# Building the edge records: centred node indices, with the source-row rounding and the first weight half moved from the vector engine to the scalar engine

A Trainium2 kernel in raw Bass, reviewed for correctness before it was run.

## The reference

~~~python
import numpy as np
import jax
import jax.numpy as jnp
def _softmax(x, axis=-1):
    return jax.nn.softmax(x, axis=axis)
def _gelu(x):
    return jax.nn.gelu(x, approximate=True)
def _silu(x):
    return jax.nn.silu(x)
def _sigmoid(x):
    return jax.nn.sigmoid(x)
def _layernorm(x, axis=-1, eps=1e-05):
    m = jnp.mean(x, axis=axis, keepdims=True)
    v = jnp.var(x, axis=axis, keepdims=True)
    return (x - m) / jnp.sqrt(v + eps)
def _scatter_add(tgt, idx, src, axis=0):
    return tgt.at[idx].add(src)
def _segment_sum(src, seg, n):
    return jax.ops.segment_sum(src, seg, n)
kernel_name = 'mk_gnn_resnorm_d4_gnn_r32_fb7b30'
def setup_inputs(seed: int=0):
    np.random.seed(seed)
    _w = jnp.asarray
    def _rec_inputs():
        import jax
        import jax.numpy as jnp
        _gk = jax.random.key(seed)
        x = -0.000202 + 1 * jax.random.normal(jax.random.fold_in(_gk, 1), (3125, 128), jnp.float32)
        _s = jax.random.randint(jax.random.fold_in(_gk, 2), (50000,), 0, 3125, jnp.int32)
        _d = jax.random.randint(jax.random.fold_in(_gk, 3), (50000,), 0, 3125, jnp.int32)
        _loop = jnp.arange(3125, dtype=jnp.int32)
        src = jnp.concatenate([_s, _d, _loop])
        dst = jnp.concatenate([_d, _s, _loop])
        _o = jnp.argsort(dst, stable=True)
        src = src[_o]
        dst = dst[_o]
        edge_attr_6 = 0.00011001 + 1.00018 * jax.random.normal(jax.random.fold_in(_gk, 12), (103125, 6), jnp.float32)
        edge_weight = jax.random.uniform(jax.random.fold_in(_gk, 15), (103125,), jnp.float32, 0.0, 0.999998)
        return (x, src, dst, edge_attr_6, edge_weight)
    x, src, dst, edge_attr_6, edge_weight = _rec_inputs()
    def _L0_gnn_setup():
        import jax, jax.numpy as jnp
        import numpy as np
        N_NODES = 50000
        N_EDGES = 25000
        D_IN = 128
        D_OUT = 128
        key = jax.random.key(seed)
        ks = jax.random.split(key, 8)
        x = jax.random.normal(ks[0], (N_NODES, D_IN), dtype=jnp.float32)
        edge_index = jax.random.randint(ks[1], (2, N_EDGES), 0, N_NODES, dtype=jnp.int64)
        s = 1.0 / np.sqrt(D_IN)
        so = 1.0 / np.sqrt(D_OUT)
        W1 = jax.random.uniform(ks[2], (D_IN, D_OUT), jnp.float32, -s, s)
        b1 = jax.random.uniform(ks[3], (D_OUT,), jnp.float32, -s, s)
        W2 = jax.random.uniform(ks[4], (D_OUT, D_OUT), jnp.float32, -so, so)
        b2 = jax.random.uniform(ks[5], (D_OUT,), jnp.float32, -so, so)
        Wres = jax.random.uniform(ks[6], (D_IN, D_OUT), jnp.float32, -s, s)
        bres = jax.random.uniform(ks[7], (D_OUT,), jnp.float32, -s, s)
        return {'x': x, 'edge_index': edge_index, 'W1': W1, 'b1': b1, 'W2': W2, 'b2': b2, 'Wres': Wres, 'bres': bres}
    _L0_gnn_all = _L0_gnn_setup()
    _L0_gnn_in = {k: v for k, v in _L0_gnn_all.items() if k in ('W1', 'b1', 'W2', 'b2', 'Wres', 'bres')}
    del _L0_gnn_all
    def _L1_gnn_setup():
        import jax, jax.numpy as jnp
        import numpy as np
        N_NODES = 3125
        N_EDGES = 50000
        D = 128
        def mean_agg(x, src, dst, n):
            s = jax.ops.segment_sum(x[src], dst, num_segments=n)
            deg = jax.ops.segment_sum(jnp.ones(src.shape[0], x.dtype), dst, num_segments=n)
            return s / jnp.maximum(deg, 1.0)[:, None]
        def gin_layer(x, Wa, ba, Wb, bb):
            h = x @ Wa.T + ba
            h = h @ Wb.T + bb
            return jax.nn.relu(h)
        key = jax.random.key(seed)
        ks = jax.random.split(key, 8)
        sc = 1.0 / np.sqrt(D)
        return {'features': jax.random.normal(ks[0], (N_NODES, D), jnp.float32), 'src': jax.random.randint(ks[1], (N_EDGES,), 0, N_NODES, jnp.int32), 'dst': jax.random.randint(ks[2], (N_EDGES,), 0, N_NODES, jnp.int32), 'W1a': jax.random.normal(ks[3], (D, D), jnp.float32) * sc, 'b1a': jnp.zeros((D,), jnp.float32), 'W1b': jax.random.normal(ks[4], (D, D), jnp.float32) * sc, 'b1b': jnp.zeros((D,), jnp.float32), 'W2a': jax.random.normal(ks[5], (D, D), jnp.float32) * sc, 'b2a': jnp.zeros((D,), jnp.float32), 'W2b': jax.random.normal(ks[6], (D, D), jnp.float32) * sc, 'b2b': jnp.zeros((D,), jnp.float32)}
    _L1_gnn_all = _L1_gnn_setup()
    _L1_gnn_in = {k: v for k, v in _L1_gnn_all.items() if k in ('W1a', 'b1a', 'W1b', 'b1b', 'W2a', 'b2a', 'W2b', 'b2b')}
    del _L1_gnn_all
    def _L2_gnn_setup():
        import jax, jax.numpy as jnp
        import numpy as np
        N, D, E = (50000, 128, 25000)
        NUM_ITERS = 4
        EPS = 0.1
        GAMMA = 0.1
        key = jax.random.key(seed)
        k1, k2, k3, k4, k5, k6 = jax.random.split(key, 6)
        x = jax.random.normal(k1, (N, D), dtype=jnp.float32)
        edge_index = jax.random.randint(k2, (2, E), 0, N, dtype=jnp.int64)
        edge_weight = jax.random.uniform(k3, (E,), dtype=jnp.float32)
        W = jax.random.normal(k4, (D, D), dtype=jnp.float32) * 0.05
        bias = jax.random.normal(k5, (D,), dtype=jnp.float32) * 0.05
        W_phi = jax.random.normal(k6, (D, D), dtype=jnp.float32) * 0.05
        return {'x': x, 'edge_index': edge_index, 'edge_weight': edge_weight, 'W': W, 'bias': bias, 'W_phi': W_phi}
    _L2_gnn_all = _L2_gnn_setup()
    _L2_gnn_in = {k: v for k, v in _L2_gnn_all.items() if k in ('W', 'bias', 'W_phi')}
    del _L2_gnn_all
    def _L3_gnn_setup():
        import jax, jax.numpy as jnp
        import numpy as np
        N_NODES = 50000
        N_EDGES = 25000
        IN_F = 128
        OUT_F = 128
        EDGE_F = 6
        key = jax.random.key(seed)
        k1, k2, k3, k4, k5, k6, k7 = jax.random.split(key, 7)
        nodeFeatures = jax.random.normal(k1, (N_NODES, IN_F), dtype=jnp.float32)
        edgeIndex = jax.random.randint(k2, (N_EDGES, 2), 0, N_NODES, dtype=jnp.int64)
        edgeFeatures = jax.random.normal(k3, (N_EDGES, EDGE_F), dtype=jnp.float32)
        lim_n = 1.0 / np.sqrt(IN_F)
        lim_e = 1.0 / np.sqrt(EDGE_F)
        W = jax.random.uniform(k4, (IN_F, OUT_F), minval=-lim_n, maxval=lim_n, dtype=jnp.float32)
        b = jax.random.uniform(k5, (OUT_F,), minval=-lim_n, maxval=lim_n, dtype=jnp.float32)
        We = jax.random.uniform(k6, (EDGE_F, OUT_F), minval=-lim_e, maxval=lim_e, dtype=jnp.float32)
        be = jax.random.uniform(k7, (OUT_F,), minval=-lim_e, maxval=lim_e, dtype=jnp.float32)
        return {'nodeFeatures': nodeFeatures, 'edgeIndex': edgeIndex, 'edgeFeatures': edgeFeatures, 'W': W, 'b': b, 'We': We, 'be': be}
    _L3_gnn_all = _L3_gnn_setup()
    _L3_gnn_in = {k: v for k, v in _L3_gnn_all.items() if k in ('W', 'b', 'We', 'be')}
    del _L3_gnn_all
    return {'x': x, 'src': src, 'dst': dst, 'edge_attr_6': edge_attr_6, 'edge_weight': edge_weight, 'L0_gnn_W1': _L0_gnn_in['W1'], 'L0_gnn_b1': _L0_gnn_in['b1'], 'L0_gnn_W2': _L0_gnn_in['W2'], 'L0_gnn_b2': _L0_gnn_in['b2'], 'L0_gnn_Wres': _L0_gnn_in['Wres'], 'L0_gnn_bres': _L0_gnn_in['bres'], 'L1_gnn_W1a': _L1_gnn_in['W1a'], 'L1_gnn_b1a': _L1_gnn_in['b1a'], 'L1_gnn_W1b': _L1_gnn_in['W1b'], 'L1_gnn_b1b': _L1_gnn_in['b1b'], 'L1_gnn_W2a': _L1_gnn_in['W2a'], 'L1_gnn_b2a': _L1_gnn_in['b2a'], 'L1_gnn_W2b': _L1_gnn_in['W2b'], 'L1_gnn_b2b': _L1_gnn_in['b2b'], 'L2_gnn_W': _L2_gnn_in['W'], 'L2_gnn_bias': _L2_gnn_in['bias'], 'L2_gnn_W_phi': _L2_gnn_in['W_phi'], 'L3_gnn_W': _L3_gnn_in['W'], 'L3_gnn_b': _L3_gnn_in['b'], 'L3_gnn_We': _L3_gnn_in['We'], 'L3_gnn_be': _L3_gnn_in['be']}
def reference(x, src, dst, edge_attr_6, edge_weight, L0_gnn_W1, L0_gnn_b1, L0_gnn_W2, L0_gnn_b2, L0_gnn_Wres, L0_gnn_bres, L1_gnn_W1a, L1_gnn_b1a, L1_gnn_W1b, L1_gnn_b1b, L1_gnn_W2a, L1_gnn_b2a, L1_gnn_W2b, L1_gnn_b2b, L2_gnn_W, L2_gnn_bias, L2_gnn_W_phi, L3_gnn_W, L3_gnn_b, L3_gnn_We, L3_gnn_be):
    import jax
    import jax.numpy as jnp
    def _L0_gnn_ref(x, edge_index, W1, b1, W2, b2, Wres, bres):
        import jax, jax.numpy as jnp
        import numpy as np
        N_NODES = 50000
        N_EDGES = 25000
        D_IN = 128
        D_OUT = 128
        src = edge_index[0]
        dst = edge_index[1]
        agg = jax.ops.segment_sum(x[src], dst, num_segments=x.shape[0])
        h = x + agg
        h = jnp.maximum(h @ W1 + b1, 0.0) @ W2 + b2
        res = x @ Wres + bres
        return res + h
    def _L1_gnn_ref(features, src, dst, W1a, b1a, W1b, b1b, W2a, b2a, W2b, b2b):
        import jax, jax.numpy as jnp
        import numpy as np
        N_NODES = 3125
        N_EDGES = 50000
        D = 128
        def mean_agg(x, src, dst, n):
            s = jax.ops.segment_sum(x[src], dst, num_segments=n)
            deg = jax.ops.segment_sum(jnp.ones(src.shape[0], x.dtype), dst, num_segments=n)
            return s / jnp.maximum(deg, 1.0)[:, None]
        def gin_layer(x, Wa, ba, Wb, bb):
            h = x @ Wa.T + ba
            h = h @ Wb.T + bb
            return jax.nn.relu(h)
        n = features.shape[0]
        h = features + mean_agg(features, src, dst, n)
        h = gin_layer(h, W1a, b1a, W1b, b1b)
        h = jax.nn.relu(h)
        h2 = h + mean_agg(h, src, dst, n)
        out = gin_layer(h2, W2a, b2a, W2b, b2b)
        return out
    def _L2_gnn_ref(x, edge_index, edge_weight, W, bias, W_phi):
        import jax, jax.numpy as jnp
        import numpy as np
        N, D, E = (50000, 128, 25000)
        NUM_ITERS = 4
        EPS = 0.1
        GAMMA = 0.1
        n, d = x.shape
        src, dst = (edge_index[0], edge_index[1])
        A = W - W.T - GAMMA * jnp.eye(d, dtype=W.dtype)
        deg = jnp.zeros((n,), dtype=x.dtype).at[dst].add(edge_weight) + 1.0
        dinv = jax.lax.rsqrt(deg)
        norm = dinv[src] * dinv[dst] * edge_weight
        self_norm = dinv * dinv
        def step(xc, _):
            h = xc @ W_phi.T
            neigh = jnp.zeros_like(h).at[dst].add(norm[:, None] * h[src])
            neigh = neigh + self_norm[:, None] * h
            conv = xc @ A.T + neigh + bias
            return (xc + EPS * jnp.tanh(conv), None)
        out, _ = jax.lax.scan(step, x, None, length=NUM_ITERS)
        return out
    def _L3_gnn_ref(nodeFeatures, edgeIndex, edgeFeatures, W, b, We, be):
        import jax, jax.numpy as jnp
        import numpy as np
        N_NODES = 50000
        N_EDGES = 25000
        IN_F = 128
        OUT_F = 128
        EDGE_F = 6
        transformed = nodeFeatures @ W + b
        edgeMsg = edgeFeatures @ We + be
        src = edgeIndex[:, 0]
        dst = edgeIndex[:, 1]
        messages = transformed[src] + edgeMsg
        aggregated = jax.ops.segment_sum(messages, dst, num_segments=nodeFeatures.shape[0])
        return jax.nn.relu(aggregated)
    edge_index = jnp.stack([src, dst])
    edge_index_t = jnp.stack([src, dst], axis=1)
    x = _layernorm(x + _L0_gnn_ref(x, edge_index, L0_gnn_W1, L0_gnn_b1, L0_gnn_W2, L0_gnn_b2, L0_gnn_Wres, L0_gnn_bres), axis=-1)
    x = _layernorm(x + _L1_gnn_ref(x, src, dst, L1_gnn_W1a, L1_gnn_b1a, L1_gnn_W1b, L1_gnn_b1b, L1_gnn_W2a, L1_gnn_b2a, L1_gnn_W2b, L1_gnn_b2b), axis=-1)
    x = _layernorm(x + _L2_gnn_ref(x, edge_index, edge_weight, L2_gnn_W, L2_gnn_bias, L2_gnn_W_phi), axis=-1)
    x = _layernorm(x + _L3_gnn_ref(x, edge_index_t, edge_attr_6, L3_gnn_W, L3_gnn_b, L3_gnn_We, L3_gnn_be), axis=-1)
    return x
_drawn_inputs = setup_inputs
def setup_inputs(seed=0):
    import zlib
    import numpy as np
    out = dict(_drawn_inputs(seed))
    spreads = {'L1_gnn_b1a': (0.0, 0.1),
     'L1_gnn_b1b': (0.0, 0.1),
     'L1_gnn_b2a': (0.0, 0.1),
     'L1_gnn_b2b': (0.0, 0.1)}
    factors = {'edge_weight': 8.0, 'L0_gnn_b1': 4.302, 'L2_gnn_bias': 6.26}
    for name, (base, spread) in spreads.items():
        noise = np.random.default_rng([zlib.crc32(name.encode()), seed]).standard_normal(out[name].shape)
        drawn = base * np.exp(spread * noise) if base else spread * noise
        out[name] = jnp.asarray(drawn.astype(out[name].dtype))
    for name, factor in factors.items():
        out[name] = (out[name] * factor).astype(out[name].dtype)
    return out
~~~

## The kernel before

This version passed the check below.

Parts that the change does not touch are left out, as marked.

~~~python
from contextlib import ExitStack
import concourse.bass as bass
from concourse import mybir
F32 = mybir.dt.float32
F16 = mybir.dt.float16
BF16 = mybir.dt.bfloat16
I32 = mybir.dt.int32
U32 = mybir.dt.uint32
ALU = mybir.AluOpType
ACT = mybir.ActivationFunctionType
AX = mybir.AxisListType.X
NODES = 3125
EDGES = 103125
D = 128
NP = 125
NC = NODES // NP
SLOTS = 64
PAIRS = (NC + 1) // 2
BT4 = 5
BLOCK = 256
WIN = BT4 * BLOCK
NBLK = BT4 * -(-(EDGES + SLOTS) // WIN)
FIND = 8
FINDS = -(-NC // FIND)
EP = NBLK * BLOCK
FE = 8
BATCH = 128 // FE
LO = NC + 1
UNITS = 15
SLOTS3 = 3
UNIT_AT = tuple(25 * (u // 3) + (0, 9, 17)[u % 3] for u in range(UNITS)) + (NP,)
UNITS_TO = (4, 8, 12, UNITS)
STEP_AT = tuple(UNIT_AT[u] for u in (0,) + UNITS_TO)
STEPS = len(STEP_AT) - 1
HALF_AT = STEP_AT[::2]
SUM_BANK = 7
GRP = 4
GROUP_AT = (0, 4, 8, 12, 16, 20, 23, NC)
GROUPS = len(GROUP_AT) - 1
GCOL = GRP * NP
REC_AT = (0, 3, 6, 11, 16, 21, NC)
RECS = len(REC_AT) - 1
KCH = 5
W_KS = ((0, 12), (12, NC))
ROUNDS = 8
S8_REST = FE * (NC - BATCH)
EPS_LN = 1e-5
GAMMA = 0.1
EPS_STEP = 0.1
WEIGHT_MAX = 1000.0
X_MAX = 60.0
X_SCALE = 1024.0
L1_MAX = 1.0
TILES = EP // 128
ORDERED = -(-EDGES // 128)
ROUND_MAGIC = 1.5 * 2 ** 23
def chunks_of(g):
    return GROUP_AT[g + 1] - GROUP_AT[g]
def groups_to(k):
    return sum(a < k for a in GROUP_AT[:-1])
def recs_to(k):
    return sum(a < k for a in REC_AT[:-1])
def layer_of(r):
    return [0, 1, 1, 2, 2, 2, 2, 3][r]
def build_program(nc, x, edge_pairs, edge_w, dst_blocks, edge_feats, w, out):
    ctx = ExitStack()
    with ctx:
        def sb(name, shape, dt=F32):
            return ctx.enter_context(nc.sbuf_tensor(name, shape, dt))
        def sem(name):
            return ctx.enter_context(nc.semaphore(name))
        count_mats = nc.dram_tensor("count_mats", (PAIRS, 2, 128, NC * NP), F16).ap()
        weight_mats = nc.dram_tensor("weight_mats", (PAIRS, 2, 128, NC * NP), F32).ap()
        inv_row = nc.dram_tensor("inv_row", (NC, NP), F32).ap()
        table = nc.dram_tensor("edge_table", (EP, 3), F32).ap()
        ps = ctx.enter_context(nc.psum_tensor("ps", [128, 8, 512], F32))
        ident = sb("ident", [128, 128])
        ident16 = sb("ident16", [128, 128], F16)
        x_buf = sb("x_buf", [128, 84 + PAIRS * 2 * NP])
        Xn = x_buf[0:NP, 0:NC * D].rearrange("p (c f) -> p c f", f=D)
        sum0 = x_buf[:, 84:84 + PAIRS * 2 * NP]
        XT = sb("XT", [D, NODES])
        parts_even = sb("parts_even", [NP, 2, NC, D], F16)
        S8 = sb("S8", [NP, NC, FE])
        dinv = sb("dinv", [NP, NC])
        degr = sb("degr", [NP, NC])
        dval = sb("dval", [128, FINDS * FIND])
        eps_col = sb("eps_col", [128, 1])
        one_col = sb("one_col", [128, 1])
        inv_n = sb("inv_n", [NP, NC])
        self_hi = sb("self_hi", [NP, NC])
        self_lo = sb("self_lo", [NP, NC])
        Wn = {k: sb("sb_" + k, [D, D]) for k in ("L0_W1", "L0_W2", "L0_Wres", "L3_W")}
        WT = {k: sb("sbT_" + k, [D, D]) for k in ("L1_W1b", "L1_W2b", "L2_W", "L2_Wphi")}
        RAW = ("L1_W1a", "L1_W2a") + tuple(WT)
        L1_W = [sb(f"L1_W{i + 1}", [D, D]) for i in range(2)]
        W8 = sb("W8", [FE, D])
        be_row = sb("be_row", [1, D])
        W8_rep = sb("W8_rep", [128, D])
        eights = sb("eights", [FE, 128])
        own_chunk = sb("own_chunk", [128, BATCH])
        bcol = sb("bcol", [D, 3])
        brow = sb("brow", [128, 5, D])
# ... lines 104 to 115 left out
        ARENA = 155520
# ... lines 117 to 133 left out
        blk_ones = at(82064, NBLK // BT4, [1], F16)
        node_no = at(75000, NBLK // BT4, [128], F16)
        before = at(17000, NBLK // BT4, [BT4, 128], F16)
        win_i = at(20000, 128, [WIN], I32)
        win = at(26000, 128, [WIN + FINDS * FIND])
        found = at(32000, 128, [FINDS, FIND], U32)
        t_rows = at(51200, 128, [TILES, 3])
        t_pairs = at(61056, 128, [TILES, 2], I32)
        t_w = at(36000, 128, [TILES])
        sdw = at(54000, 128, [NC, SLOTS, 3])
        w_slots = at(0, NP, [NC, SLOTS])
        rec = [at(40000 + 3328 * i, NP, [NC + 1, SLOTS], F16) for i in range(4)]
        hiR, loR, w1R, w2R = rec
        cntR = at(100000, NP, [NC, SLOTS])
        REC_MAX = max(z - a for a, z in zip(REC_AT, REC_AT[1:]))
        hi32 = at(106400, NP, [REC_MAX, SLOTS - 1])
        lo32 = at(111400, NP, [REC_MAX, SLOTS - 1])
        raw_w = at(108280, D, [len(RAW), D])
        here = at(88000, 128, [ORDERED], I32)
        after = at(91232, 128, [ORDERED], I32)
        STG_C = NC * 2 * NP
        stg_all = at(0, 128, [2, STG_C // 2 + STG_C])
        stg_c = [at(37500 * i, 128, [2, NC, NP], F16) for i in range(2)]
        stg_w = [at(37500 * i + 12500, 128, [2, NC, NP]) for i in range(2)]
        STEP_MAX = max(z - a for a, z in zip(STEP_AT, STEP_AT[1:]))
        hot_hi = [at(75000 + 8704 * i, 128, [STEP_MAX, 128], F16) for i in range(2)]
        HALF_MAX = max(z - a for a, z in zip(HALF_AT, HALF_AT[1:]))
        hot_lo = [at(92408 + 10452 * i, 128, [3, HALF_MAX, LO], F16) for i in range(2)]
        iota_hi = at(114000, 128, [128], F16)
        iota_lo = at(114256, 128, [LO], F16)
        code_base = at(114700, 128, [1])
# ... lines 165 to 171 left out
        RING = 4
# ... lines 173 to 177 left out
        Y = [at(108000 + 2048 * i, NP, [GRP, D]) for i in range(2)]
        Z = [at(112096 + 2048 * i, NP, [GRP, D]) for i in range(2)]
# ... lines 180 to 195 left out
        h_dram = nc.dram_tensor("h_rows", (NODES, D), F32).ap()
# ... lines 197 to 218 left out
        s8_ps = sem("s8_ps")
        s8_ok = sem("s8_ok")
        node_no_ok = sem("node_no_ok")
        before_ok = sem("before_ok")
        table_in = sem("table_in")
        table_ok = sem("table_ok")
        table_out = sem("table_out")
        rec_ok = sem("rec_ok")
        col_ps = sem("col_ps")
        col_ok = sem("col_ok")
        wt_ps = sem("wt_ps")
        wt_ok = sem("wt_ok")
        wt_copied = sem("wt_copied")
        ident_ok = sem("ident_ok")
        fold_copied = sem("fold_copied")
        fold_ps = sem("fold_ps")
        inv_out = sem("inv_out")
        inv_in = sem("inv_in")
        deg_ok = sem("deg_ok")
        sq_ok = sem("sq_ok")
        xt_ps = sem("xt_ps")
        xt0_ok = sem("xt0_ok")
        parts0_ok = sem("parts0_ok")
        round_ok = sem("round_ok")
        iotas = sem("iotas")
        dve_chain = sem("dve_chain")
        eq_ok = sem("eq_ok")
        hots_ok = sem("hots_ok")
        sums_ok = sem("sums_ok")
        counts_out = sem("counts_out")
        weights_out = sem("weights_out")
# ... lines 250 to 291 left out
        SUMS_PAD = 8
        OUT_PAD = 4
# ... lines 294 to 302 left out
        def _(sp):
            sp.dma_start(blk_first, dst_blocks[:, 0:1].rearrange("(p a) o -> p (a o)", a=BT4),
                         allow_slow_non_contiguous=True).then_inc(first_in, 16)
            sp.dma_start(t_pairs, edge_pairs.rearrange("(p t) c -> p t c", t=TILES)).then_inc(table_in, 16)
            sp.dma_start(t_w, edge_w.rearrange("(p t) -> p t", t=TILES)).then_inc(table_in, 16)
            sp.wait_ge(table_ok, 1)
            sp.dma_start(table.rearrange("(p t) c -> p t c", t=TILES), t_rows).then_inc(table_out, 16)
            sp.wait_ge(win_in, 16)
            flat = dst_blocks.rearrange("a b -> (a b)")
# ... lines 312 to 338 left out
            def fast_loads():
# ... lines 340 to 364 left out
                for i, (r, g, m) in enumerate(items):
# ... lines 366 to 369 left out
                    if layer_of(r) == 2:
                        a, z = (NP * k for k in W_KS[m])
                        sp.dma_start(ring_w[i % RING][:, 0:n, :, :].rearrange("p c k n -> p c (k n)"),
                                     weight_mats.rearrange("a j p n -> (a j) p n")[cs, :, a:z].rearrange("c p n -> p c n")).then_inc(slot_in[i % RING], 16)
                    else:
                        sp.dma_start(ring_c[i % RING][:, 0:n, :, :].rearrange("p c k n -> p c (k n)"),
                                     count_mats.rearrange("a j p n -> (a j) p n")[cs].rearrange("c p n -> p c n")).then_inc(slot_in[i % RING], 16)
                stores()
            by_mode(sp, fast_loads, general)
        @block.gpsimd
        def _(pool):
            nc.gpsimd.iota(node_no, [[NC, 128]], base=-(NODES // 2), channel_multiplier=0,
                           allow_small_or_imprecise_dtypes=True)
            nc.gpsimd.memset(blk_ones, 1.0).then_inc(node_no_ok, 1)
            nc.gpsimd.memset(ident[:, :], 0.0)
            nc.gpsimd.memset(eps_col[:, :], EPS_LN)
            nc.gpsimd.memset(one_col[:, :], 1.0)
            nc.gpsimd.iota(dval[:, :], [[1, FINDS * FIND]], base=0, channel_multiplier=NC,
                           allow_small_or_imprecise_dtypes=True)
            nc.gpsimd.iota(win[:, WIN:], [[1, FINDS * FIND]], base=0, channel_multiplier=NC,
                           allow_small_or_imprecise_dtypes=True)
            nc.gpsimd.iota(self_hi[:, :], [[0, NC]], base=0, channel_multiplier=1,
                           allow_small_or_imprecise_dtypes=True)
            nc.gpsimd.iota(self_lo[:, :], [[1, NC]], base=1, channel_multiplier=0,
                           allow_small_or_imprecise_dtypes=True)
            nc.gpsimd.memset(W8[:, :], 0.0).then_inc(consts, 1)
            pool.wait_ge(consts, 1)
            nc.gpsimd.affine_select(out=ident[:, :], in_=ident[:, :], compare_op=ALU.not_equal, fill=1.0,
                                    base=0, pattern=[[-1, 128]], channel_multiplier=1).then_inc(consts, 1)
            pool.wait_ge(blk_ok, 1)
            nc.gpsimd.indirect_dma_start(win_i, None, dst_blocks.rearrange("(a b) c -> a (b c)", b=BT4),
                                         bass.IndirectOffsetOnAxis(win_ati[:, :], 1)).then_inc(win_in, 16)
            table_v = table.rearrange("(a b) t -> a (b t)", b=SLOTS)
            pool.wait_ge(table_out, 16)
            for c in range(NC):
                if c % FIND == 0:
                    pool.wait_ge(ptr_ok, c // FIND + 1)
                nc.gpsimd.indirect_dma_start(sdw[:, c].rearrange("p s t -> p (s t)"), None, table_v,
                                             bass.IndirectOffsetOnAxis(ptr3[:, c:c + 1], 1)).then_inc(sd_in[recs_to(c + 1) - 1], 16)
            nc.gpsimd.iota(slot_no, [[1, SLOTS]], base=0, channel_multiplier=0,
                           allow_small_or_imprecise_dtypes=True)
            nc.gpsimd.iota(iota_hi, [[1, 128]], base=0, channel_multiplier=0,
                           allow_small_or_imprecise_dtypes=True)
            nc.gpsimd.iota(iota_lo, [[1, LO]], base=0, channel_multiplier=0,
                           allow_small_or_imprecise_dtypes=True).then_inc(iotas, 1)
            def general():
                nc.gpsimd.iota(g_node, [[1, NC], [NC, NP]], base=0, channel_multiplier=0,
                               allow_small_or_imprecise_dtypes=True)
                nc.gpsimd.memset(g_zero, 0.0).then_inc(g_consts, 1)
                pool.wait_ge(g_in, 32)
                for r in range(ROUNDS):
# ... lines 421 to 424 left out
                    with pool.Fori(0, TILES // 2) as i:
                        for j in range(2):
                            tile = TILES * r + 2 * i + j
                            pool.wait_ge(g_used, tile + TILES + 1)
                            nc.gpsimd.tensor_copy(g_idx[j], g_pairs[:, bass.ds(2 * i + j, 1), 0]).then_inc(g_idx_ok, 1)
                            pool.wait_ge(g_idx_ok, tile + 1)
                            pool.sem_inc(g_idx_seen, 1)
# ... lines 432 to 439 left out
                                                 bass.IndirectOffsetOnAxis(ptr8[:, c:c + 1], 1)).then_inc(attrs_in[c % 3], 16)
            by_mode(pool, fast, general)
        @block.vector
        def _(dve):
            v = nc.vector
            chain = [0]
            def link(ins):
                ins.then_inc(dve_chain, 1)
                chain[0] += 1
                dve.wait_ge(dve_chain, chain[0])
            dve.wait_ge(first_in, 16)
            link(v.tensor_scalar(blk_firstf, blk_first, -float(NODES // 2), None, ALU.add))
            dve.wait_ge(node_no_ok, 1)
            for a in range(BT4):
                v.tensor_scalar(before[:, a], node_no, blk_firstf[:, a:a + 1], None, ALU.is_gt).then_inc(before_ok, 1)
            d_c = dval[0:NP, 0:NC].unsqueeze(2)
            dve.wait_ge(first_ps, 1)
            link(v.tensor_scalar(win_at[:, :], ps[:, 0, 0:1], -1.0, 0.0, ALU.add, ALU.max))
            link(v.tensor_scalar(win_at[:, :], win_at[:, :], float(NBLK - BT4), float(BLOCK), ALU.min, ALU.mult))
            v.tensor_copy(win_ati[:, :], win_at[:, :]).then_inc(blk_ok, 1)
            dve.wait_ge(table_in, 32)
            v.tensor_copy(t_rows[:, :, 0:2], t_pairs)
            v.tensor_copy(t_rows[:, :, 2], t_w).then_inc(table_ok, 1)
            link(v.memset(flags[:, :], 0.0))
            link(v.tensor_reduce(flags[:, 2:3], t_w, AX, ALU.max, apply_absolute_value=True))
            v.tensor_scalar(flags[:, 2:3], flags[:, 2:3], WEIGHT_MAX, None, ALU.is_gt)
            dve.wait_ge(consts, 2)
            v.tensor_copy(ident16[:, :], ident[:, :]).then_inc(ident_ok, 1)
            v.tensor_copy(eights[:, :].rearrange("p (c f) -> p c f", f=FE),
                          ident[0:FE, 0:FE].unsqueeze(1).to_broadcast([FE, BATCH, FE]))
            v.tensor_reduce(own_chunk[:, :], ident[:, :].rearrange("p (c f) -> p c f", f=FE), AX, ALU.add)
            v.memset(stats[:, :, :, :], 0.0)
            v.memset(l1_max, 0.0)
            dve.wait_ge(win_in, 16)
            link(v.tensor_copy(win[:, 0:WIN], win_i))
            for i in range(FINDS):
                cs = slice(FIND * i, min(FIND * i + FIND, NC))
                n = cs.stop - cs.start
                link(v.max_index(found[:, i, :], dval[:, FIND * i:FIND * i + FIND], win))
                link(v.tensor_scalar(ptrf[:, cs], found[:, i, 0:n], win_at[:, :], float(EP - SLOTS), ALU.add, ALU.min))
                v.tensor_scalar(ptr3[:, cs], ptrf[:, cs], 3.0, None, ALU.mult)
                v.tensor_scalar(ptr8[:, cs], ptrf[:, cs], float(FE), None, ALU.mult).then_inc(ptr_ok, 1)
            dve.wait_ge(order_in, 32)
            link(v.tensor_tensor(after, after, here, ALU.subtract))
# ... lines 484 to 487 left out
            dve.wait_ge(table_out, 16)
            v.memset(code_base, -1.0)
            for r_ in rec:
                v.memset(r_[:, NC, :], 0.0)
            v.tensor_copy(hiR[:, 0:NC, last], self_hi[:, :])
            v.tensor_copy(loR[:, 0:NC, last], self_lo[:, :])
            v.memset(w1R[:, 0:NC, last], 1.0)
            v.memset(w2R[:, 0:NC, last], 0.0)
            def records(i):
                cs, n = slice(REC_AT[i], REC_AT[i + 1]), REC_AT[i + 1] - REC_AT[i]
                dve.wait_ge(sd_in[i], 16 * n)
                source, weight = sdw[0:NP, cs, 0:last, 0], sdw[0:NP, cs, :, 2]
                hi, lo, w1, w2 = (r_[:, cs, 0:last] for r_ in rec)
                cnt, wm = cntR[:, cs, :], w_slots[:, cs, :]
                v.tensor_tensor(cnt, sdw[0:NP, cs, :, 1], d_c[:, cs].to_broadcast([NP, n, SLOTS]), ALU.is_equal)
                link(v.tensor_scalar(hi32[:, 0:n, :], source, 1.0 / NC, -0.5 + 0.5 / NC, ALU.mult, ALU.add))
                v.tensor_tensor(wm, weight, cnt, ALU.mult)
                link(v.tensor_scalar(hi, hi32[:, 0:n, :], ROUND_MAGIC, -ROUND_MAGIC, ALU.add, ALU.add))
                v.tensor_copy(w1, wm[:, :, 0:last])
                link(v.scalar_tensor_tensor(lo32[:, 0:n, :], hi, -float(NC), source, ALU.mult, ALU.add))
                v.tensor_reduce(S8[:, cs, 0], cnt, AX, ALU.add)
                v.scalar_tensor_tensor(lo, lo32[:, 0:n, :], 1.0, cnt[:, :, 0:last], ALU.add, ALU.mult)
                v.tensor_tensor(w2, wm[:, :, 0:last], w1, ALU.subtract).then_inc(rec_ok, 1)
                link(v.tensor_reduce(S8[:, cs, 1], wm, AX, ALU.add))
            records(0)
            records(1)
            dve.wait_ge(x_in, 32)
            link(v.tensor_reduce(flags[0:NP, 4:5], Xn[:, :, :].rearrange("p c f -> p (c f)"), AX, ALU.max,
                                 apply_absolute_value=True))
            v.tensor_scalar(flags[0:NP, 4:5], flags[0:NP, 4:5], X_MAX, None, ALU.is_gt)
            records(2)
            dve.wait_ge(round_ok, 1)
            v.scalar_tensor_tensor(parts_even[:, 1], Xn[:, :, :], X_SCALE, parts_even[:, 0], ALU.mult,
                                   ALU.subtract).then_inc(parts0_ok, 1)
            records(3)
            dve.wait_ge(w_in, 16 * 21)
            v.tensor_tensor(W8[0:1, :], W8[0:1, :], be_row[:, :], ALU.add).then_inc(w8_in, 1)
            for i, k in enumerate(("L1_W1a", "L1_W1b", "L1_W2a", "L1_W2b")):
                v.tensor_reduce(l1_max[:, i:i + 1], raw_w[:, RAW.index(k), :], AX, ALU.max, apply_absolute_value=True)
            v.tensor_reduce(l1_max[:, 4:5], bcol[:, 1:3], AX, ALU.max, apply_absolute_value=True)
            link(v.tensor_reduce(l1_max[0:1, 5:6], brow[0:1, 2, :], AX, ALU.max, apply_absolute_value=True))
# ... lines 529 to 540 left out
            v.tensor_tensor(brow[0:NP, 2:4, :], brow[0:NP, 2:4, :],
                            ps[0:NP, 5, 2 * D:4 * D].rearrange("p (i f) -> p i f", f=D), ALU.add).then_inc(wt_ok, 1)
            dve.wait_ge(w8_ps, 1)
            v.tensor_copy(W8_rep[:, :], ps[:, SUM_BANK, 0:D]).then_inc(w8_ok, 1)
            records(5)
            link(v.tensor_reduce(flags[0:NP, 1:2], cntR[:, 0:NC, last], AX, ALU.max))
            v.tensor_reduce(flags[:, 0:1], flags[:, :], AX, ALU.max).then_inc(flag_ok, 1)
            def degrees():
                link(v.tensor_scalar(inv_n[:, :], S8[:, :, 0], 1.0, None, ALU.max))
                link(v.reciprocal(inv_n[:, :], inv_n[:, :]))
                v.tensor_scalar(degr[:, :], S8[:, :, 1], 1.0, None, ALU.add).then_inc(deg_ok, 1)
            degrees()
            dve.wait_ge(flag_ps, 1)
# ... lines 554 to 595 left out
            def split(r, g, n, src, general):
# ... lines 597 to 604 left out
                link(v.tensor_copy(to[:, 0, cs, :], src))
                v.tensor_tensor(to[:, 1, cs, :], src, to[:, 0, cs, :], ALU.subtract).then_inc(parts_ready, 1)
            def scaled(r, g, n, src, z, scale, general):
                if general:
                    link(v.tensor_tensor(z, src, scale, ALU.mult))
                    split(r, g, n, z, True)
                else:
                    v.tensor_tensor(rows32(r + 1)[:, GROUP_AT[g]:GROUP_AT[g] + n, :], src, scale, ALU.mult).then_inc(parts_ready, 1)
            def first_sum(q, general):
                r, g = divmod(q, GROUPS)
# ... lines 615 to 633 left out
                if layer_of(r) == 0:
                    v.tensor_tensor(t1, xt, pa, ALU.add).then_inc(t1_ready, 1)
                elif layer_of(r) == 1:
                    inv = inv_deg[:, g, 0:n]
# ... lines 638 to 640 left out
                    link(v.tensor_tensor(t1, pa, inv, ALU.mult))
                    v.tensor_tensor(t1, t1, xt, ALU.add).then_inc(t1_ready, 1)
                elif layer_of(r) == 3 and not general:
                    dve.wait_ge(xt_ready, GROUPS * (r - 1) + g + 1)
                    v.tensor_tensor(t1, pa, xt, ALU.subtract).then_inc(t1_ready, 1)
                else:
                    v.tensor_copy(t1, pa).then_inc(t1_ready, 1)
            def finish(q, general):
# ... lines 649 to 654 left out
                scale = dinv[:, cs].unsqueeze(2).to_broadcast([NP, n, D])
                def bias(k):
                    return brow[0:NP, k:k + 1, :].to_broadcast([NP, n, D])
                dve.wait_ge(s2_done, q + 1)
                if r == 0:
                    v.tensor_tensor(y, pc, bias(0), ALU.add).then_inc(s2_read, 1)
                    dve.wait_ge(s2_read, q + 1)
                    layer_norm(xn, y, i, n).then_inc(v_ready, 1)
                    dve.wait_ge(v_ready, q + 1)
                    split(r, g, n, xn, general)
                elif r == 1:
                    if g >= 2:
                        dve.wait_ge(s3_done, q - 1)
                    v.tensor_tensor(y, pc, bias(2), ALU.add).then_inc(s2_read, 1)
                    dve.wait_ge(s2_read, q + 1)
                    v.tensor_scalar(y, y, 0.0, None, ALU.max).then_inc(v_ready, 1)
                    dve.wait_ge(v_ready, q + 1)
                    split(r, g, n, y, general)
                elif r == 2:
                    dve.wait_ge(s3_done, q - 1)
                    v.tensor_tensor(y, pc, bias(3), ALU.add).then_inc(s2_read, 1)
                    dve.wait_ge(s2_read, q + 1)
                    link(v.scalar_tensor_tensor(y, y, 0.0, xn, ALU.max, ALU.add))
# ... lines 678 to 681 left out
                elif layer_of(r) == 2:
                    cn = Cn[:, cs, :]
                    link(v.tensor_tensor(y, pb, scale, ALU.mult))
                    v.tensor_tensor(y, y, pc, ALU.add).then_inc(s2_read, 1)
                    dve.wait_ge(s2_read, q + 1)
                    v.tensor_tensor(y, y, bias(4), ALU.add).then_inc(pre_tanh, 1)
                    dve.wait_ge(tanh_ok, q - 3 * GROUPS + 1)
                    if r < 6:
                        v.scalar_tensor_tensor(cn, z, EPS_STEP, cn, ALU.mult, ALU.add).then_inc(v_ready, 1)
                        dve.wait_ge(v_ready, q + 1)
                        scaled(r, g, n, cn, z, scale, general)
# ... lines 693 to 698 left out
                else:
                    v.scalar_tensor_tensor(y, pc, 0.0, xn, ALU.max, ALU.add).then_inc(s2_read, 1)
                    dve.wait_ge(s2_read, q + 1)
                    if g >= 2:
                        dve.wait_ge(y_out[g % 2], 16 * (g // 2))
                    layer_norm(z, y, i, n).then_inc(y_ready, 1)
            def moments_0(g):
# ... lines 706 to 708 left out
                dve.wait_ge(s2_done, g + 1)
                v.tensor_tensor(y, pc, brow[0:NP, 0:1, :].to_broadcast([NP, n, D]), ALU.add).then_inc(s2_read, 1)
                dve.wait_ge(s2_read, g + 1)
                for c in range(n):
# ... lines 713 to 718 left out
            def scales_0(g):
# ... lines 720 to 722 left out
                v.scalar_tensor_tensor(shift[:, i, 0:n], mv[:, i, 0:n, 0], -1.0, rstd[:, i, 0:n],
                                       ALU.mult, ALU.mult).then_inc(scale_ready, 1)
            def rest_0(g):
                cs = slice(GROUP_AT[g], GROUP_AT[g + 1])
                dve.wait_ge(hi_ok, g + 1)
                v.tensor_tensor(parts(1)[:, 1, cs, :], Xn[:, cs, :], parts(1)[:, 0, cs, :], ALU.subtract).then_inc(parts_ready, 1)
                dve.sem_inc(t1_ready, 1)
            def attributes(c):
# ... lines 731 to 733 left out
                link(v.tensor_tensor(buf, buf, slot_used.unsqueeze(2).to_broadcast([NP, SLOTS, FE]), ALU.mult))
                v.tensor_reduce(S8[:, c, 2:FE], buf[:, :, 2:FE].rearrange("p s f -> p f s"), AX, ALU.add).then_inc(attrs_ok, 1)
            def spread_w8():
                v.tensor_tensor(W8_by_chunk, W8_rep[:, :].unsqueeze(1).to_broadcast([128, BATCH, D]),
                                own_chunk[:, :].unsqueeze(2).to_broadcast([128, BATCH, D]), ALU.mult).then_inc(w8_ok, 1)
            def fast():
                dve.wait_ge(iotas, 1)
# ... lines 741 to 764 left out
            def general():
# ... lines 766 to 769 left out
                def one_hots(a, m):
                    with dve.Fori(0, TILES // 2) as i:
                        for j in range(2):
# ... lines 773 to 776 left out
                            v.tensor_scalar(g_hot[j], g_node, g_dst[:, tile], g_feats[:, tile, m],
                                            ALU.is_equal, ALU.mult).then_inc(g_hot_ok, 1)
                def take(a, n_part):
                    dve.wait_ge(g_used, TILES * (a + 1) + 2)
# ... lines 781 to 804 left out
                    at_branch = chain[0], lns[0]
                    path()
                    chain[0], lns[0] = at_branch
                return run
            by_mode(dve, count_again(fast), count_again(general))
        @block.scalar
        def _(act):
            s = nc.scalar
            act.wait_ge(table_out, 16)
            for k, t in Wn.items():
                act.dma_start(t[:, :], w[k]).then_inc(w_in, 16)
            for i, k in enumerate(RAW):
                act.dma_start(raw_w[:, i, :], w[k]).then_inc(w_in, 16)
            for i, k in enumerate(("L0_b2", "L0_bres", "L1_b1b", "L1_b2b", "L2_bias")):
                act.dma_start(brow[:, i, :], w[k].rearrange("(o d) -> o d", o=1).to_broadcast([128, D])).then_inc(w_in, 16)
            for g in range(GROUPS):
                n = chunks_of(g) * NP
                act.wait_ge(xt_ps, g + 1)
                s.activation(XT[:, NP * GROUP_AT[g]:NP * GROUP_AT[g] + n], ps[:, 6 + g % 2, 0:n], ACT.Copy).then_inc(xt0_ok, 1)
            act.wait_ge(x_in, 32)
            s.activation(parts_even[:, 0], Xn[:, :, :], ACT.Copy, scale=X_SCALE).then_inc(round_ok, 1)
            def record_columns(b):
                g, k = divmod(b, 4)
                n = min(4, PAIRS - 4 * g)
                act.wait_ge(col_ps, b + 1 if g < 3 else 16)
                src = record_bank(b, n).rearrange("p (q t) -> p q t", t=NP).unsqueeze(3).to_broadcast([128, n, NP, 2])
                if k == 1:
                    ins = s.activation(lo_c[:, 4 * g:4 * g + n, :, :], src, ACT.Identity, bias=code_base, scale=1.0)
                else:
                    to = hi_c[:, 4 * g:4 * g + n, :, :] if k == 0 else w_c[:, 4 * g:4 * g + n, :, k - 2, :]
                    ins = s.activation(to, src, ACT.Copy)
                ins.then_inc(col_ok, 1)
            for b in range(4):
                record_columns(b)
            for i, k in enumerate(WT):
                if k != "L2_W":
                    act.wait_ge(wt_ps, len(WT))
                    s.activation(WT[k][:, :], ps[:, 4, i * D:i * D + D], ACT.Copy).then_inc(wt_copied, 1)
            for b in range(4, 8):
                record_columns(b)
            act.wait_ge(fold_ps, 1)
            s.activation(L1_W[0][:, :], ps[:, 5, 0:D], ACT.Copy)
            s.activation(L1_W[1][:, :], ps[:, 5, D:2 * D], ACT.Copy).then_inc(fold_copied, 1)
            for b in range(8, 16):
                record_columns(b)
            act.wait_ge(deg_ok, 1)
            s.activation(degr[:, :], degr[:, :], ACT.Sqrt).then_inc(sq_ok, 1)
            def relu_bias(q):
                r, g = divmod(q, GROUPS)
                n = chunks_of(g) * NP
                act.wait_ge(s1_done, q + 1)
                if q >= 2:
                    act.wait_ge(s2_done, q - 1)
                s.activation(T2[q % 2][:, 0:n], ps[:, 2 + q % 2, 0:n], ACT.Relu,
                             bias=bcol[:, 0:1]).then_inc(t2_ready, 1)
            def columns(q):
                r, g = divmod(q, GROUPS)
                n = chunks_of(g) * NP
                act.wait_ge(s3_done, q + 1)
                s.activation(XT[:, NP * GROUP_AT[g]:NP * GROUP_AT[g] + n], ps[:, 6 + q % 2, 0:n], ACT.Copy).then_inc(xt_ready, 1)
            def fast():
                def sums_of(u, weight):
                    bank, n = 2 * (u % SLOTS3), UNIT_AT[u + 1] - UNIT_AT[u]
                    src = ps[:, bank:bank + 2, 0:2 * LO * n].rearrange("p b (t m) -> p m b t", m=2 * LO)
                    return src[:, LO * weight:LO * weight + NC]
                def leave(q, odd, u):
                    cols = slice(UNIT_AT[u], UNIT_AT[u + 1])
                    act.wait_ge(sums_ok, UNITS * q + u + 1 + SUMS_PAD)
                    s.activation(stg_c[odd].rearrange("p j k t -> p k j t")[:, :, :, cols], sums_of(u, 0),
                                 ACT.Copy).then_inc(counts_out, 1)
                    s.activation(stg_w[odd].rearrange("p j k t -> p k j t")[:, :, :, cols], sums_of(u, 1),
                                 ACT.Copy).then_inc(weights_out, 1)
                def sum_out(q):
                    act.wait_ge(agg0_done, q + 3)
                    s.activation(sum0[:, bass.ds(q * (2 * NP), 2 * NP)], ps[:, SUM_BANK, 0:2 * NP], ACT.Copy,
                                 scale=1.0 / X_SCALE).then_inc(sum0_out, 1)
                def pair(q, odd, first=False):
                    act.wait_ge(stg_free, q + 1)
                    act.wait_ge(agg0_done, q + 1)
                    for u in range(UNITS):
                        leave(q, odd, u)
# ... lines 886 to 894 left out
            def general():
                act.wait_ge(deg_ok, 2)
                s.activation(degr[:, :], degr[:, :], ACT.Sqrt).then_inc(sq_ok, 1)
                after_build(True)
            def after_build(general):
                def take_degrees(g):
                    n = chunks_of(g) * NP
                    act.wait_ge(rep_ps, g + 1)
                    s.activation(inv_deg[:, g, 0:n], ps[:, g % 2, 0:n], ACT.Copy).then_inc(rep_ok, 1)
                if general:
                    for g in range(GROUPS):
                        take_degrees(g)
                lns = [0]
                if not general:
                    relu_bias(0)
                    for g in range(GROUPS):
                        i, n, cs = g % 2, chunks_of(g), slice(GROUP_AT[g], GROUP_AT[g + 1])
                        if g + 1 < GROUPS:
                            relu_bias(g + 1)
                        act.wait_ge(var_ready, g + 1)
                        s.activation(std[:, i, 0:n], mv[:, i, 0:n, 1], ACT.Sqrt, bias=eps_col[0:NP, :]).then_inc(std_ready, 1)
                        if g:
                            columns(g - 1)
                        act.wait_ge(scale_ready, g + 1)
                        for c in range(n):
                            ins = s.activation(Xn[:, GROUP_AT[g] + c, :], Y[i][:, c, :], ACT.Identity,
                                               bias=shift[:, i, c:c + 1], scale=rstd[:, i, c:c + 1])
                        ins.then_inc(v_ready, 1)
                        act.wait_ge(v_ready, g + 1)
                        s.activation(parts(1)[:, 0, cs, :], Xn[:, cs, :], ACT.Copy).then_inc(hi_ok, 1)
                    lns[0] = GROUPS
                for q in range(0 if general else GROUPS, ROUNDS * GROUPS):
# ... lines 927 to 930 left out
                    if r == 7 and g == 0:
                        act.wait_ge(s8_ps, 1)
                        s.activation(S8T[:, 0, :], ps[:, 3, 0:NP], ACT.Copy)
                        s.activation(S8T[0:S8_REST, 1, :], ps[0:S8_REST, 3, NP:2 * NP], ACT.Copy).then_inc(s8_ok, 1)
                    if not general and 1 <= q and (q - 1) // GROUPS < 7:
                        columns(q - 1)
                    if layer_of(r) == 2:
                        act.wait_ge(pre_tanh, q - 3 * GROUPS + 1)
                        s.activation(Z[i][:, 0:n, :], Y[i][:, 0:n, :], ACT.Tanh).then_inc(tanh_ok, 1)
                    if r in (0, 2, 6, 7):
                        lns[0] += 1
                        act.wait_ge(var_ready, lns[0])
                        s.activation(std[:, i, 0:n], mv[:, i, 0:n, 1], ACT.Sqrt, bias=eps_col[0:NP, :]).then_inc(std_ready, 1)
                    if general and r < 6:
                        columns(q)
            by_mode(act, fast, general)
        @block.tensor
        def _(pe):
# ... lines 949 to 961 left out
            def record_rows(b):
                g, k = divmod(b, 4)
                if k == 0:
                    pe.wait_ge(rec_ok, recs_to(min(8 * g + 8, NC)))
                if 4 <= b < 12:
                    pe.wait_ge(col_ok, b - 3)
# ... lines 968 to 1264 left out
_WEIGHTS = {
# ... lines 1266 to 1272 left out
def kernel(**inputs):
# ... lines 1274 to 1292 left out
    aps = {k: nc.dram_tensor("in_" + k, a.shape, mybir.dt.from_np(a.dtype), kind="ExternalInput").ap()
           for k, a in arrays.items()}
    out = nc.dram_tensor("out", (NODES, D), F32, kind="ExternalOutput").ap()
# ... lines 1296 to 1300 left out
~~~

## The change

The change takes work off the vector engine while the edge records are built. Source and destination numbers go into the edge table already shifted by `MID`, so the scalar engine can get the source's row with one scaled add of the rounding constant and one subtraction of it. The scalar engine also makes the fp16 first half of each weight. `hi32` becomes two alternating buffers, and new semaphores (`rec_hi_ok`, `wm_ok`, `w1_ok`) hand the pieces between the two engines.

~~~diff
--- before.py
+++ after.py
@@ -53,8 +53,9 @@
 L1_MAX = 1.0
 TILES = EP // 128
 ORDERED = -(-EDGES // 128)
 ROUND_MAGIC = 1.5 * 2 ** 23
+MID = NC // 2
 def chunks_of(g):
     return GROUP_AT[g + 1] - GROUP_AT[g]
 def groups_to(k):
     return sum(a < k for a in GROUP_AT[:-1])
@@ -84,8 +85,10 @@
         S8 = sb("S8", [NP, NC, FE])
         dinv = sb("dinv", [NP, NC])
         degr = sb("degr", [NP, NC])
         dval = sb("dval", [128, FINDS * FIND])
+        dmid = sb("dmid", [128, NC])
+        magic_col = sb("magic_col", [128, 2])
         eps_col = sb("eps_col", [128, 1])
         one_col = sb("one_col", [128, 1])
         inv_n = sb("inv_n", [NP, NC])
         self_hi = sb("self_hi", [NP, NC])
@@ -145,9 +148,9 @@
         rec = [at(40000 + 3328 * i, NP, [NC + 1, SLOTS], F16) for i in range(4)]
         hiR, loR, w1R, w2R = rec
         cntR = at(100000, NP, [NC, SLOTS])
         REC_MAX = max(z - a for a, z in zip(REC_AT, REC_AT[1:]))
-        hi32 = at(106400, NP, [REC_MAX, SLOTS - 1])
+        hi32 = [at(o, NP, [REC_MAX, SLOTS - 1]) for o in (106400, 113000)]
         lo32 = at(111400, NP, [REC_MAX, SLOTS - 1])
         raw_w = at(108280, D, [len(RAW), D])
         here = at(88000, 128, [ORDERED], I32)
         after = at(91232, 128, [ORDERED], I32)
@@ -230,8 +233,12 @@
         wt_ok = sem("wt_ok")
         wt_copied = sem("wt_copied")
         ident_ok = sem("ident_ok")
         fold_copied = sem("fold_copied")
+        rec_hi_chain = sem("rec_hi_chain")
+        rec_hi_ok = sem("rec_hi_ok")
+        wm_ok = sem("wm_ok")
+        w1_ok = sem("w1_ok")
         fold_ps = sem("fold_ps")
         inv_out = sem("inv_out")
         inv_in = sem("inv_in")
         deg_ok = sem("deg_ok")
@@ -385,8 +392,12 @@
             nc.gpsimd.memset(eps_col[:, :], EPS_LN)
             nc.gpsimd.memset(one_col[:, :], 1.0)
             nc.gpsimd.iota(dval[:, :], [[1, FINDS * FIND]], base=0, channel_multiplier=NC,
                            allow_small_or_imprecise_dtypes=True)
+            nc.gpsimd.iota(dmid[:, :], [[1, NC]], base=-MID, channel_multiplier=NC,
+                           allow_small_or_imprecise_dtypes=True)
+            nc.gpsimd.memset(magic_col[:, 0:1], ROUND_MAGIC)
+            nc.gpsimd.memset(magic_col[:, 1:2], -ROUND_MAGIC)
             nc.gpsimd.iota(win[:, WIN:], [[1, FINDS * FIND]], base=0, channel_multiplier=NC,
                            allow_small_or_imprecise_dtypes=True)
             nc.gpsimd.iota(self_hi[:, :], [[0, NC]], base=0, channel_multiplier=1,
                            allow_small_or_imprecise_dtypes=True)
@@ -451,15 +462,15 @@
             link(v.tensor_scalar(blk_firstf, blk_first, -float(NODES // 2), None, ALU.add))
             dve.wait_ge(node_no_ok, 1)
             for a in range(BT4):
                 v.tensor_scalar(before[:, a], node_no, blk_firstf[:, a:a + 1], None, ALU.is_gt).then_inc(before_ok, 1)
-            d_c = dval[0:NP, 0:NC].unsqueeze(2)
+            d_c = dmid[0:NP, :].unsqueeze(2)
             dve.wait_ge(first_ps, 1)
             link(v.tensor_scalar(win_at[:, :], ps[:, 0, 0:1], -1.0, 0.0, ALU.add, ALU.max))
             link(v.tensor_scalar(win_at[:, :], win_at[:, :], float(NBLK - BT4), float(BLOCK), ALU.min, ALU.mult))
             v.tensor_copy(win_ati[:, :], win_at[:, :]).then_inc(blk_ok, 1)
             dve.wait_ge(table_in, 32)
-            v.tensor_copy(t_rows[:, :, 0:2], t_pairs)
+            v.tensor_scalar(t_rows[:, :, 0:2], t_pairs, -float(MID), None, ALU.add)
             v.tensor_copy(t_rows[:, :, 2], t_w).then_inc(table_ok, 1)
             link(v.memset(flags[:, :], 0.0))
             link(v.tensor_reduce(flags[:, 2:3], t_w, AX, ALU.max, apply_absolute_value=True))
             v.tensor_scalar(flags[:, 2:3], flags[:, 2:3], WEIGHT_MAX, None, ALU.is_gt)
@@ -499,17 +510,18 @@
                 source, weight = sdw[0:NP, cs, 0:last, 0], sdw[0:NP, cs, :, 2]
                 hi, lo, w1, w2 = (r_[:, cs, 0:last] for r_ in rec)
                 cnt, wm = cntR[:, cs, :], w_slots[:, cs, :]
                 v.tensor_tensor(cnt, sdw[0:NP, cs, :, 1], d_c[:, cs].to_broadcast([NP, n, SLOTS]), ALU.is_equal)
-                link(v.tensor_scalar(hi32[:, 0:n, :], source, 1.0 / NC, -0.5 + 0.5 / NC, ALU.mult, ALU.add))
-                v.tensor_tensor(wm, weight, cnt, ALU.mult)
-                link(v.tensor_scalar(hi, hi32[:, 0:n, :], ROUND_MAGIC, -ROUND_MAGIC, ALU.add, ALU.add))
-                v.tensor_copy(w1, wm[:, :, 0:last])
+                dve.wait_ge(rec_hi_ok, i + 1)
                 link(v.scalar_tensor_tensor(lo32[:, 0:n, :], hi, -float(NC), source, ALU.mult, ALU.add))
+                v.tensor_tensor(wm, weight, cnt, ALU.mult).then_inc(wm_ok, 1)
                 v.tensor_reduce(S8[:, cs, 0], cnt, AX, ALU.add)
-                v.scalar_tensor_tensor(lo, lo32[:, 0:n, :], 1.0, cnt[:, :, 0:last], ALU.add, ALU.mult)
-                v.tensor_tensor(w2, wm[:, :, 0:last], w1, ALU.subtract).then_inc(rec_ok, 1)
-                link(v.tensor_reduce(S8[:, cs, 1], wm, AX, ALU.add))
+                v.scalar_tensor_tensor(lo, lo32[:, 0:n, :], float(MID + 1), cnt[:, :, 0:last], ALU.add, ALU.mult)
+                dve.wait_ge(wm_ok, i + 1)
+                v.tensor_reduce(S8[:, cs, 1], wm, AX, ALU.add)
+                dve.wait_ge(w1_ok, i + 1)
+                link(v.tensor_tensor(w2, wm[:, :, 0:last], w1, ALU.subtract))
+                dve.sem_inc(rec_ok, 1)
             records(0)
             records(1)
             dve.wait_ge(x_in, 32)
             link(v.tensor_reduce(flags[0:NP, 4:5], Xn[:, :, :].rearrange("p c f -> p (c f)"), AX, ALU.max,
@@ -816,12 +828,23 @@
             for i, k in enumerate(RAW):
                 act.dma_start(raw_w[:, i, :], w[k]).then_inc(w_in, 16)
             for i, k in enumerate(("L0_b2", "L0_bres", "L1_b1b", "L1_b2b", "L2_bias")):
                 act.dma_start(brow[:, i, :], w[k].rearrange("(o d) -> o d", o=1).to_broadcast([128, D])).then_inc(w_in, 16)
+            def records(i):
+                cs, n = slice(REC_AT[i], REC_AT[i + 1]), REC_AT[i + 1] - REC_AT[i]
+                whole = hi32[i % 2][:, 0:n, :]
+                act.wait_ge(sd_in[i], 16 * n)
+                s.activation(whole, sdw[0:NP, cs, 0:SLOTS - 1, 0], ACT.Identity, bias=magic_col[0:NP, 0:1],
+                             scale=1.0 / NC).then_inc(rec_hi_chain, 1)
+                act.wait_ge(rec_hi_chain, i + 1)
+                s.activation(hiR[:, cs, 0:SLOTS - 1], whole, ACT.Identity, bias=magic_col[0:NP, 1:2]).then_inc(rec_hi_ok, 1)
+                act.wait_ge(wm_ok, i + 1)
+                s.activation(w1R[:, cs, 0:SLOTS - 1], w_slots[:, cs, 0:SLOTS - 1], ACT.Copy).then_inc(w1_ok, 1)
             for g in range(GROUPS):
                 n = chunks_of(g) * NP
                 act.wait_ge(xt_ps, g + 1)
                 s.activation(XT[:, NP * GROUP_AT[g]:NP * GROUP_AT[g] + n], ps[:, 6 + g % 2, 0:n], ACT.Copy).then_inc(xt0_ok, 1)
+            records(0)
             act.wait_ge(x_in, 32)
             s.activation(parts_even[:, 0], Xn[:, :, :], ACT.Copy, scale=X_SCALE).then_inc(round_ok, 1)
             def record_columns(b):
                 g, k = divmod(b, 4)
@@ -833,19 +856,24 @@
                 else:
                     to = hi_c[:, 4 * g:4 * g + n, :, :] if k == 0 else w_c[:, 4 * g:4 * g + n, :, k - 2, :]
                     ins = s.activation(to, src, ACT.Copy)
                 ins.then_inc(col_ok, 1)
+            records(1)
+            records(2)
             for b in range(4):
                 record_columns(b)
+            records(3)
             for i, k in enumerate(WT):
                 if k != "L2_W":
                     act.wait_ge(wt_ps, len(WT))
                     s.activation(WT[k][:, :], ps[:, 4, i * D:i * D + D], ACT.Copy).then_inc(wt_copied, 1)
             for b in range(4, 8):
                 record_columns(b)
+            records(4)
             act.wait_ge(fold_ps, 1)
             s.activation(L1_W[0][:, :], ps[:, 5, 0:D], ACT.Copy)
             s.activation(L1_W[1][:, :], ps[:, 5, D:2 * D], ACT.Copy).then_inc(fold_copied, 1)
+            records(5)
             for b in range(8, 16):
                 record_columns(b)
             act.wait_ge(deg_ok, 1)
             s.activation(degr[:, :], degr[:, :], ACT.Sqrt).then_inc(sq_ok, 1)
~~~

## The check

The check is the build for the chip, then a run in the instruction-level simulator with its race detector on. The run must end, and the outputs must be finite and agree with the reference within bounds. The ways it can end:

A. it passes
B. a data race: two accesses to the same memory (SBUF, PSUM or DRAM) that nothing orders, a PSUM bank conflict among them
C. a semaphore race: a wait that different increments can meet, or an increment or clear that is not ordered with a wait and can change what the wait sees
D. deadlock or hang: instructions wait on each other for ever, whether the build finds the cycle, the simulator stops, or the run times out
E. NaN or inf turns up in an output or on the way
F. wrong values: finite, but they differ from the reference by more than the check allows
G. a read of memory that was never written or still holds another tile's data, or an access out of bounds
H. the build refuses the kernel: no space, an operand or instruction that the hardware rules do not allow, or a check of the builder such as low-precision accumulation
I. the chip stops the program with an error

## The review, before the run

**Numerics, safe.** Write s = 25h + l, so the table holds s − 12. Then (s − 12)/25 = h + (l − 12)/25, at most 0.48 from h. Adding `ROUND_MAGIC` rounds to h whether the engine rounds once or twice, and subtracting it is exact. `lo32` is l − 12 and `float(MID + 1)` makes it l + 1, as before. The destination compare uses `dmid`, shifted by the same 12. The search still uses unshifted `dval` and `win`, and the destinations in `win` come from `dst_blocks`.

**Constants, safe.** `magic_col` and `dmid` are written on Pool before the `consts` increment. Pool waits on `consts` before it issues the gathers, and both readers wait on `sd_in[i]`.

**Semaphores, safe.** There are six trips on each side. `wm_ok`, `rec_hi_ok`, `w1_ok` and `rec_hi_chain` each get one increment per trip and are waited on at `i + 1`. `sem_inc(rec_ok, 1)` follows a `link`, after both scalar-engine results have been awaited. PE therefore sees `hiR` and `w1R` complete.

**Vector order, safe.** `wm` reads `cnt` after the `link` on `lo32`. `lo` reads `lo32` after the same link. `w2` waits for `w1_ok`.

**Deadlock, mostly closed.** ACT runs `records(0..2)` before `record_columns(0..3)`, and those need `recs_to(8)` = 3 records. Columns 4 to 7 need four records, and `records(3)` precedes them. Columns 8 to 15 need all six, and `records(5)` precedes them. Of the trips, `round_ok` needs only `records(0)`, and it also needs `x_in`. The vector engine's `records(4)` lies in lines not shown. It must come before any wait on `fold_copied`.

**Space and operands, probably fine.** Two small tensors are added. The bias columns have the same form as `code_base`.

**Arena placement, the least trusted place.** `at` offsets are bytes: `cntR` at 100000 with 25·64·4 = 6400 bytes ends exactly at `hi32`'s 106400. One `hi32` buffer is REC_MAX·63·4 = 5·252 = 1260 bytes.

- The first buffer covers 106400 to 107660, clear of `raw_w` at 108280.
- `lo32` covers 111400 to 112660.
- The second buffer starts at 113000 and ends at 114260.
- `iota_hi = at(114000, 128, [128], F16)` covers 114000 to 114256, and `iota_lo` starts at 114256.

The second `hi32` buffer therefore runs over all of `iota_hi` and the first two elements of `iota_lo`.

Which trips reach that far? `REC_AT` gives lengths 3, 3, 5, 5, 5, 4, and odd trips use the second buffer.

- Trip 1 has length 3 and ends at 113756, clear.
- Trip 3 has length 5 and ends at 114260, over both tables.
- Trip 5 has length 4 and ends at 114008, over four elements of `iota_hi`.

Is there an order between the writers? Pool writes `iota_hi` and `iota_lo` right after issuing the 25 gathers, with no wait in between. ACT writes `whole` on trip 3 after `act.wait_ge(sd_in[i], 16 * n)`. That wait orders it after the gathers' data, not after the Pool instructions that follow the gathers. ACT never waits on `iotas` here, and Pool waits on nothing from ACT before those iotas.

So the scalar-engine write and read of `hi32[1]` and the Pool writes touch the same bytes on partitions 0 to 124 unordered. The old code put nothing at those addresses that early, so the missing wait was harmless.

If the race went unreported, two outcomes are bad. Iotas landing first would leave `iota_hi` holding fragments of 1.5·2^23 + h, which spoils the one-hot compares. Iotas landing between the two activations would spoil `hi`. The race detector should speak before any output is compared.

Chances: A 4%, B 85%, C 1%, D 3%, E 1%, F 3%, G 1%, H 2%, I 0%.

Forecast: B

## The result

The version failed with a data race.

~~~text
RaceCondition: Single-core race (core 0)
WRITE(arena) without proper synchronization with prior op WRITE(arena) which is Pool instruction #47, but this WRITE is only synchronized with Pool instructions through #19.
Prior Instruction I-425 :  PL Iota out=[dt.float16@arena_set+57000:[[77760, 128], [1, 128]]] pattern=[[1, 128]] base=0 channel_multiplier=0 
Current Instruction I-4319 : ACT Activation wait:S[sd_in3]>=80 out=[dt.float32@arena_set+28250:[[38880, 125], [1, 315]]] in=[dt.float32@arena_set+15612:[[38880, 125], [192, 5], [3, 63]], dt.float32@magic_col_set:[[2, 125], [1, 1]], 0.04, 0] func=ActivationFunctionType.Identity  update:S[rec_hi_chain]++1
~~~

## The repair

A later version passed the same check. Against the failing version:

~~~diff
--- before.py
+++ after.py
@@ -143,19 +143,19 @@
         t_rows = at(51200, 128, [TILES, 3])
         t_pairs = at(61056, 128, [TILES, 2], I32)
         t_w = at(36000, 128, [TILES])
         sdw = at(54000, 128, [NC, SLOTS, 3])
         w_slots = at(0, NP, [NC, SLOTS])
         rec = [at(40000 + 3328 * i, NP, [NC + 1, SLOTS], F16) for i in range(4)]
         hiR, loR, w1R, w2R = rec
         cntR = at(100000, NP, [NC, SLOTS])
         REC_MAX = max(z - a for a, z in zip(REC_AT, REC_AT[1:]))
-        hi32 = [at(o, NP, [REC_MAX, SLOTS - 1]) for o in (106400, 113000)]
+        hi32 = [at(o, NP, [REC_MAX, SLOTS - 1]) for o in (106400, 112664)]
         lo32 = at(111400, NP, [REC_MAX, SLOTS - 1])
         raw_w = at(108280, D, [len(RAW), D])
         here = at(88000, 128, [ORDERED], I32)
         after = at(91232, 128, [ORDERED], I32)
         STG_C = NC * 2 * NP
         stg_all = at(0, 128, [2, STG_C // 2 + STG_C])
         stg_c = [at(37500 * i, 128, [2, NC, NP], F16) for i in range(2)]
         stg_w = [at(37500 * i + 12500, 128, [2, NC, NP]) for i in range(2)]
         STEP_MAX = max(z - a for a, z in zip(STEP_AT, STEP_AT[1:]))
~~~

## Why

The fault is the address of the second rounding buffer: `hi32 = [at(o, NP, [REC_MAX, SLOTS - 1]) for o in (106400, 113000)]`. Arena offsets are bytes.

`REC_AT = (0, 3, 6, 11, 16, 21, NC)` gives `REC_MAX` = 5. The buffer therefore holds 5·63 = 315 fp32 values, or 1260 bytes, and runs from 113000 to 114260. `iota_hi = at(114000, 128, [128], F16)` holds 114000 to 114256, and `iota_lo` begins at 114256. The new buffer covers all of `iota_hi` and the first two elements of `iota_lo`, on partitions 0 to 124.

The message gives the same numbers in elements.

- The Pool `Iota` writes `dt.float16@arena_set+57000`, which is byte 114000, with 128 elements from base 0. That is `iota_hi`.
- The ACT `Activation` writes `dt.float32@arena_set+28250`, which is byte 113000, with 315 elements.
- Its wait, `S[sd_in3]>=80`, is `act.wait_ge(sd_in[i], 16 * n)` with i = 3 and n = 5. This is `records(3)` on the scalar engine, and `hi32[i % 2]` selects the second buffer.

Trip 1 uses the same buffer but has three chunks, so it ends at 113756 and stays clear. Trip 3 is the first to reach byte 114000. Trip 5 has four chunks and ends at 114008, so it overlaps too. The run stopped before any report on it.

Nothing orders the two writes. In Pool's code the iotas of `iota_hi` and `iota_lo` stand after the last gather. `sd_in[3]` counts the completion of the gathers for chunks 11 to 15, which Pool issues earlier. The scalar engine takes no wait on `iotas` before this activation, and the Pool iotas wait for nothing from the scalar engine. The tool says this as Pool instruction #47 against an order known only through #19.

The repair moves the buffer to 112664. `lo32` has the same shape at 111400 and ends at 112660, so the new start is four bytes above it. The new end is 112664 + 1260 = 113924, which is 76 bytes below `iota_hi`. The two sets of bytes are disjoint on every trip, so this is a cure and needs no new wait. It is the only line shown to change, and the later version passed.

The other parts of the change therefore needed no repair. The shift by `MID`, `dmid`, `magic_col`, the four new semaphores, the reordered vector work and the placing of `records(i)` on the scalar engine all stay as they were.

A wait could have gone wrong here. If the scalar engine had waited on `iotas` before writing, the pair would be ordered, but trip 3 would still overwrite a table that the fast path waits for with `dve.wait_ge(iotas, 1)`. That would satisfy the detector on this pair and keep the damage (not run). Holding the Pool iotas back until all rounding trips are done would protect the table at the cost of a wait (not run).

The evidence does not settle what the outputs would have been. The lines that read `iota_hi` are left out, and the run stopped at the race.

## On a chip

It would be expected to do harm on a chip, though no chip run is shown: the Trainium skill's page "Trainium Architecture — The Big Picture" says engines run independently and that unsynchronised access to the same memory is a real hazard. By the code's addresses, iotas that land first lose `iota_hi` to the rounded values on trip 3, and iotas that land between the two activations of trip 3 or trip 5 spoil `hi`.

## The review in hindsight

The review forecast B and named the pair of writers that the tool reported. The deciding step was to turn each arena offset into a byte range, with "The second buffer starts at 113000 and ends at 114260" set against the range of `iota_hi`.

It then asked which trips reach that far, and found trip 1 clear and trip 3 "over both tables". The tool's wait on `sd_in3` with a count of 80 confirms trip 3.

The other necessary step was to read what `sd_in[i]` proves: "That wait orders it after the gathers' data, not after the Pool instructions that follow the gathers."

One point could have been stated more sharply. The review speaks of "the missing wait", but not every wait would do. If the scalar engine waited for the iotas, the table would still be overwritten, as the review's own case of iotas landing first shows. Moving the address, as the repair did, removes the overlap itself.

## What to carry to other kernels

When a hand-placed arena gains a second buffer, work out its byte range at the largest trip and compare it with every tile that may be live at the same time, on both sides, not only the one it was placed after. Overlap may appear on some trips only: here, of the trips that use the second buffer, the three-chunk trip was clear and the five-chunk and four-chunk trips were not. A wait for the full count of a DMA's semaphore says that the DMA's data has landed; it does not order instructions that the issuing engine runs afterwards. Where both buffers are live, move one, since ordering the writes does not stop one from destroying the other.
